# A change to a kernel

A Trainium2 kernel in raw Bass. Each change is traced through the code before it is run; then its result is given, and at the end why.

## The inputs

The reference program's inputs, by name, type and shape:

~~~text
x: float32 [6250, 256]
src: int32 [100000]
dst: int32 [100000]
edge_weight: float32 [100000]
L0_gnn_W0: float32 [256, 256]
L0_gnn_b0: float32 [256]
L0_gnn_g0: float32 [256]
L0_gnn_beta0: float32 [256]
L0_gnn_W1: float32 [256, 256]
L0_gnn_b1: float32 [256]
L0_gnn_g1: float32 [256]
L0_gnn_beta1: float32 [256]
L0_ffn_Wr: float32 [256, 8]
L0_ffn_br: float32 [8]
L0_ffn_ln_g: float32 [8, 256]
L0_ffn_ln_b: float32 [8, 256]
L0_ffn_W1: float32 [8, 256, 1024]
L0_ffn_b1: float32 [8, 1024]
L0_ffn_W2: float32 [8, 1024, 256]
L0_ffn_b2: float32 [8, 256]
L1_gnn_W_self: float32 [256, 256]
L1_gnn_b_self: float32 [256]
L1_gnn_W_msg: float32 [256, 256]
L1_gnn_b_msg: float32 [256]
L1_gnn_ln_gamma: float32 [256]
L1_gnn_ln_beta: float32 [256]
L1_ffn_attention_mask: float32 [8, 1, 1, 512]
L1_ffn_wr: float32 [256, 1]
L1_ffn_br: float32 [1]
L1_ffn_w1: float32 [256, 1024]
L1_ffn_b1: float32 [1024]
L1_ffn_w2: float32 [1024, 256]
L1_ffn_b2: float32 [256]
~~~

## The kernel

This version passes the check below. Parts that the changes do not touch are left out, as marked.

~~~python
from contextlib import ExitStack
import numpy as np
import concourse.bass as bass
from concourse import mybir
ALU = mybir.AluOpType
ACT = mybir.ActivationFunctionType
AX = mybir.AxisListType.X
F32 = mybir.dt.float32
BF16 = mybir.dt.bfloat16
F16 = mybir.dt.float16
U16 = mybir.dt.uint16
I32 = mybir.dt.int32
P = 128
N = 6250
D = 256
KB = D // P
H = 1024
HB = H // P
NT = -(-N // P)
LAST = N - (NT - 1) * P
E = 100000
EC = 784
EROWS = E // EC
ETAIL = E - EROWS * EC
EU = 7
GROUPS = 4
SU = GROUPS * EU
HALF, QUARTERS = 4, 4
CH = EC
PLAN = HALF * QUARTERS
PIECES = -(-(E // P + NT) // (2 * PLAN)) * 2 * PLAN
QW = CH
# ... lines 33 to 39 stand in the diff
PLACED = EC - SENT
MID = EC // 2
EVEN = EROWS // 16 * 16
KEYBITS = 13
NONE = P
LOWBITS = 9
LOW = 1 << LOWBITS
EX = 8
TOP = 2
FT = 256
MOE_TILES = (TOP * N + EX * (FT - 1)) // FT
KEEP = N // 2 - 1
MOD_TILES = -(-KEEP // FT)
MOD_COLS = MOD_TILES * FT // P
EPS = 1e-5
ROUNDS, WAYS = 4, 15
U = 7
STEPS = NT // U
TWICE = 64 + NT
assert CH % SU == 0 and CH * P >= E and BLOCKS * BLOCK == CH and BLOCK < P and CH < 1 << 10
assert PLACED == MID and PLACED % U == 0
assert STEPS * U == NT and MOE_TILES % 2 == 0
class Chain:
    def __init__(self, eng, sem):
        self.eng, self.sem, self.n, self.base = eng, sem, 0, 0
    def done(self, ins):
        ins.then_inc(self.sem, 1)
        self.n += 1
    def settle(self, but=0):
        self.eng.wait_ge(self.sem, self.base + self.n - but)
    def link(self, ins):
        self.done(ins)
        self.settle()
    def enter(self, i, per):
        self.start, self.per, self.base = self.n, per, i * per
    def leave(self, iterations):
        assert self.n - self.start == self.per, (self.n - self.start, self.per)
        self.n, self.base = self.start + iterations * self.per, 0
def gate(eng, sem, value, passed):
    eng.wait_ge(sem, value)
    eng.sem_inc(passed, 1)
def rows(dram, t, n=P):
    return dram[t * P:t * P + n, :]
def tiles(dram, a, b):
    return dram[a * P:b * P, :].rearrange("(t p) d -> p t d", p=P)
class Program:
    def __init__(self, nc, ctx):
        self.nc, self.ctx, self.names, self.stage = nc, ctx, 0, ""
    def sb(self, name, shape, dt=F32, ctx=None):
        return (ctx or self.ctx).enter_context(self.nc.sbuf_tensor(self.stage + name, shape, dt))
    def ps(self, name, shape, ctx):
        return ctx.enter_context(self.nc.psum_tensor(self.stage + name, shape, F32))
    def sem(self, name, ctx):
        return self.nc.alloc_semaphore(self.stage + name)
def sort_edges_and_normalize(p, io, dram):
    nc = p.nc
    with ExitStack() as ctx:
        key = [p.sb(f"key{k}", [P, EC], I32, ctx) for k in range(2)]
        weight = p.edge_weight[:, 0:EC]
        win_i = p.sb("win_i", [P, EC], I32, ctx)
        win = p.sb("win", [P, EC], F16, ctx)
# ... lines 101 to 103 left out
        pos_i = p.sb("pos_i", [P, EC], I32, ctx)
        lane = p.sb("lane", [P, EC], I32, ctx)
        local = p.sb("local_sh", [P, EC], I32, ctx)
        addr = [p.sb("addr0", [P, EC], I32, ctx), p.addr1]
        rec = [p.sb("rec0", [P, EC], I32, ctx)[:], p.rec1[:, :, 0]]
        running, base_i = pos_i[:].bitcast(F32), lane
        before = p.sb("before16", [P, P], F16, ctx)
# ... lines 111 to 116 left out
        fill = room[:, 0:2 * QW].bitcast(I32)
# ... lines 118 to 138 left out
        scatter = Scatter(p, ctx, dram["table0"], addr[0], rec[0].unsqueeze(2))
# ... lines 140 to 178 left out
        def _(act):
# ... lines 180 to 188 left out
            with act.Fori(0, PLACED // U) as i:
# ... lines 190 to 200 left out
        def _(sp):
            def load(out, source, sem):
                for a, b in ((0, EVEN), (EVEN, EROWS)):
                    sp.dma_start(out[a:b, :], source[a * EC:b * EC].rearrange("(p c) -> p c", c=EC)).then_inc(sem, 16)
                sp.dma_start(out[EROWS:EROWS + 1, 0:ETAIL],
                             source[EROWS * EC:E].rearrange("(a c) -> a c", a=1)).then_inc(sem, 16)
# ... lines 207 to 217 left out
            sp.dma_start(xb[0:LAST, NT - 1, :], rows(io["x"], NT - 1, LAST)).then_inc(s_x, 16)
            sp.wait_ge(s_zero, 1)
            zeros = 0
            for name in ("moe_in", "moe_out"):
                flat = dram[name].rearrange("(g r) d -> g (r d)", r=4)
                total = flat.shape[0]
                first = 0 if name.endswith("in") else total - P // 4
                for g in range(first, total, P):
# ... lines 226 to 231 left out
            with nc.allow_non_contiguous_dma("small parameters"):
                for dst, source in p.small:
                    sp.dma_start(dst, source).then_inc(s_small, 16)
# ... lines 235 to 238 left out
        def _(pe):
# ... lines 240 to 258 left out
            def rank(r):
                k, first, end, slots, order = runs[r]
                pe.wait_ge(s_base, k + 1)
                for t in range(NT):
# ... lines 263 to 267 left out
                    for n, out in enumerate([slot] if end - first == MID else [slot[:, 0, :], slot[:, 1, :]]):
                        cols = slice(first + n * MID, first + (n + 1) * MID)
# ... lines 270 to 275 left out
            for k in range(4):
                for kb in range(KB):
# ... lines 278 to 280 left out
                    for jb in range(KB):
                        last = nc.tensor.transpose(psw[n % 2][:, jb * P:(jb + 1) * P],
                                                   wload[:, k, jb, kb * P:(kb + 1) * P], p.ident[:])
                    last.then_inc(s_wT, 1)
# ... lines 285 to 294 left out
            with pe.Fori(0, PLACED // U) as i:
# ... lines 296 to 302 left out
        def _(dve):
            c = Chain(dve, s_dve)
            M = TWICE
            def count(k):
                with dve.Fori(0, STEPS) as i:
# ... lines 308 to 333 left out
            def rank(r):
                k, first, end, slots, order = runs[r]
                def make(t, u):
                    nc.vector.tensor_scalar(mask[:, u, first:end], win[:, first:end], p.iota[:, bass.ds(t, 1)], None,
# ... lines 338 to 343 left out
                with dve.Fori(0, STEPS) as i:
                    for u in range(U):
# ... lines 346 to 348 left out
                        gate(dve, s_pos, NT * r + t + 1, s_seen)
                        out, hit = pos[:, first:end], mask[:, u, first:end].bitcast(U16)
                        if end - first > MID:
# ... lines 352 to 423 left out
            with dve.Fori(0, STEPS) as i:
# ... lines 425 to 436 left out
            with dve.Fori(0, PLACED // U) as i:
                for j in range(U):
                    n = U * i + j
                    dve.wait_ge(s_placed, n + 2)
                    at = bass.ds(n, 1)
                    nc.vector.tensor_scalar(hot[:, j, CH + 2 * P:CH + 3 * P], numbers[:, 0:P], edge_lane[:, at], None,
                                            ALU.is_equal).then_inc(s_lane, 1)
                    nc.vector.tensor_scalar(hot[:, j, 0:CH], numbers, edge_col[:, at], None,
# ... lines 445 to 450 left out
class RowNorm:
    def __init__(self, p, ctx, room=None):
# ... lines 453 to 462 left out
    def take(self, row, t):
        return self.p.nc.vector.bn_stats(self.stats[:, bass.ds(t, 1), :].rearrange("p a s -> p (a s)"), row)
# ... lines 465 to 488 left out
    def apply(self, dve, buf, out):
# ... lines 490 to 492 left out
        with dve.Fori(0, STEPS) as i:
# ... lines 494 to 497 left out
    def apply_rest(self, act, buf, out):
        act.wait_ge(self.s_shift, 1)
        with act.Fori(0, STEPS) as i:
# ... lines 501 to 511 left out
def send_steps(sp, made, dram, buf, sem):
    with sp.Fori(0, STEPS) as i:
# ... lines 514 to 517 left out
class Binning:
    def __init__(self, p, ctx, bins, chunks):
# ... lines 520 to 525 left out
        self.total_i = p.sb(tag + "total_i", [P, bins + 1], I32, ctx)
# ... lines 527 to 538 left out
    def products(self, pe, k, count, s_count):
# ... lines 540 to 542 left out
        nc.tensor.matmul(self.ps[:, 64:64 + B], p.ones[:], self.count[:], start=True, stop=True)
        nc.tensor.matmul(self.ps[0:B, 128:129], self.count[:], p.ones[:, 0:1], start=True, stop=True).then_inc(self.s_sums, 1)
        pe.wait_ge(self.s_whole, k + 1)
        nc.tensor.matmul(self.ps[0:B, 192:193], p.upto[0:B, 0:B], self.full[0:B, B:B + 1],
                         start=True, stop=True).then_inc(self.s_cum, 1)
        pe.wait_ge(self.s_ended, k + 1)
        for a in range(0, self.chunks, 512):
            n = min(512, self.chunks - a)
            last = nc.tensor.matmul(self.psrow[0:1, a:a + n], p.ones[0:B, 0:1], self.ended[0:B, a:a + n],
                                    start=True, stop=True)
        last.then_inc(self.s_row, 1)
    def starts(self, dve, c, k, shift, chunk):
        p, nc, B = self.p, self.p.nc, self.bins
        c.done(nc.vector.memset(self.onesb[:], 1.0))
        c.done(nc.vector.memset(self.total[:], 0.0))
        c.settle()
        dve.wait_ge(self.s_sums, k + 1)
        c.done(nc.vector.tensor_copy(self.start[:], self.ps[:, 0:B]))
        c.done(nc.vector.tensor_scalar(self.total[:, 0:B], self.ps[:, 64:64 + B], float(chunk - 1), None, ALU.add))
        c.done(nc.vector.tensor_scalar(self.total[0:B, B:B + 1], self.ps[0:B, 128:129], float(chunk - 1), None, ALU.add))
        c.settle()
        c.link(nc.vector.tensor_copy(self.total_i[:], self.total[:, 0:B + 1]))
        c.link(nc.vector.tensor_single_scalar(self.total_i[:], self.total_i[:], shift, ALU.arith_shift_right))
        c.link(nc.vector.tensor_copy(self.full[:], self.total_i[:]))
        nc.vector.tensor_tensor_scan(self.cum[:], self.onesb[:], self.full[:, 0:B], 0.0,
                                     ALU.mult, ALU.add).then_inc(self.s_whole, 1)
        dve.wait_ge(self.s_whole, k + 1)
        c.link(nc.vector.tensor_tensor(self.cum[:], self.cum[:], self.full[:, 0:B], ALU.subtract))
        c.link(nc.vector.tensor_scalar(self.cum[:], self.cum[:], float(chunk), -1.0, ALU.mult, ALU.add))
        c.link(nc.vector.tensor_tensor(self.start[:], self.start[:], self.cum[:], ALU.add))
    def table(self, dve, c, k, row):
        p, nc, B, M = self.p, self.p.nc, self.bins, self.chunks
        dve.wait_ge(self.s_cum, k + 1)
        c.link(nc.vector.tensor_copy(self.total[0:B, B + 1:B + 2], self.ps[0:B, 192:193]))
        nc.vector.tensor_scalar(self.ended[0:B, :], p.chunk_no[0:B, 0:M], self.total[0:B, B + 1:B + 2], None,
                                ALU.is_ge).then_inc(self.s_ended, 1)
        dve.wait_ge(self.s_row, k + 1)
        c.link(nc.vector.tensor_scalar(row[0:1, 0:M], self.psrow[0:1, 0:M], float(B - 1), None, ALU.min))
def at_least_one(eng, value, most):
    register = eng.alloc_register()
    eng.reg_alu(register, value, 1, ALU.max)
    return eng.snap(register, min_val=1, max_val=most)
def sum_over_edges(p, source, order, weighted, table, own=None, by_row=None):
    nc, v = p.nc, p.nc.vector
    with ExitStack() as ctx:
        cols = D if weighted else D + 1
        fields = 2 if weighted else 1
        last_slot = SU - 1
        got = p.sb("got", [P, SU + (by_row is not None), cols], F32, ctx)
        onehot = p.sb("onehot", [P, QUARTERS * HALF, P], F32, ctx)
        spare = p.sb("spare", [P, 4], F32, ctx)
        if weighted:
            banks = [p.ps(f"sums{i}", [P, 512], ctx) for i in range(4)]
            sums = [[banks[2 * half + j // 2][:, j % 2 * D:(j % 2 + 1) * D] for j in range(HALF)]
                    for half in range(2)]
        else:
            banks = [p.ps(f"sums{i}", [P, 512], ctx) for i in range(8)]
            sums = [[banks[half * HALF + j][:, 0:cols] for j in range(HALF)] for half in range(2)]
        s = lambda name: p.sem(name, ctx)
        s_got = [s(f"s_got{h}") for h in range(GROUPS)]
        s_added = [s(f"s_added{j}") for j in range(HALF)]
# ... lines 604 to 612 stand in the diff
            own_bias = p.rec1[0:1, 0:D // 2, :].rearrange("a c f -> a (c f)").bitcast(F32)
            ps_flip = [p.ps(f"own_ps_flip{q}", [P, 512], ctx) for q in range(2)]
            ps_own = [p.ps(f"own_ps{q}", [P, 512], ctx) for q in range(2)]
            banks = banks + ps_flip + ps_own
            s_put, s_flip, s_copied, s_own, s_taken, s_kept = (
                s("own_" + x) for x in ("s_put", "s_flip", "s_copied", "s_own", "s_taken", "s_kept"))
        plan = p.plan[0:1, 0:PIECES // PLAN * (PLAN + QUARTERS)].rearrange("a (g v) -> a g v", v=PLAN + QUARTERS)
        freed = p.plan[0:1, PIECES // PLAN * (PLAN + QUARTERS):]
        if table is not None:
            room = p.acc[:].rearrange("p t d -> p (t d)")
            at = 0
            def take(width, of=P, within=None):
                nonlocal at
                at += width
                return room[0:of, at - width:at]
            raw = take(CH * fields).bitcast(I32).rearrange("p (q a) -> p q a", a=fields)
            dense = [take(CH) for k in range(fields)]
            dense_flip = [take(BLOCKS * P, BLOCK) for k in range(fields)]
            chunk, place, above, below = (take(PIECES) for k in range(4))
            reach = [min(BLOCK + NT, PIECES - BLOCK * b) for b in range(BLOCKS)]
            pick = [take(n, BLOCK) for n in reach]
            started = take(PIECES, NT)
            nothing = take(256, 1).bitcast(F16)
            spot = onehot[:].rearrange("p k m -> p (k m)")
            local_i = spot[:, 0:CH].bitcast(I32)
            ended, counts, groups = (spot[0:NT, a:a + n] for a, n in
                                     ((CH, PIECES), (CH + PIECES, P), (CH + PIECES + P, CH // EU)))
            row_i = room[0:1, at:at + PIECES].bitcast(I32)
            at += PIECES
            cell, cell_i = p.sb("cell", [P, 5], F32, ctx), p.sb("cell_i", [P, 2], I32, ctx)
            s_raw, s_dve, s_table, s_dense, s_ended, s_started, s_tiles, s_turned, s_kept_flip, s_low, s_high = (
                s("u_" + x) for x in ("s_raw", "s_dve", "s_table", "s_dense", "s_ended", "s_started", "s_tiles", "s_turned",
                                      "s_kept_flip", "s_low", "s_high"))
            s_pick, s_picked, s_plan, s_placed, s_zeroed = (
                s("u_" + x) for x in ("s_pick", "s_picked", "s_plan", "s_placed", "s_zeroed"))
            early = 2 * fields * CH
            parts = [(0, 512), (512, PIECES)]
            count_row = banks[1][0:1, PIECES - 512:PIECES - 512 + CH // EU]
        block = ctx.enter_context(nc.Block())
        STEP = 2 * PLAN
        STEPE = PIECES // STEP
        PER = STEP // HALF
        assert STEPE > NT // 2
        def over_steps(eng, step):
            if own is None:
                with eng.Fori(0, STEPE) as i:
                    step(i, 0)
            else:
                with eng.Fori(0, NT // 2) as i:
                    step(i, 2)
                for i in range(NT // 2, STEPE):
                    step(i, NT % 2 if i == NT // 2 else 0)
        @block.sync
        def _(sp):
            if table is not None:
                sp.dma_start(raw, table.rearrange("(p q) a -> p q a", p=P)).then_inc(s_raw, 16)
            if by_row is not None and table is not None:
                sp.wait_ge(s_table, 1)
# ... lines 671 to 678 stand in the diff
                    skip_runtime_bounds_check_because="the table counts groups of four pieces, from one up")
                for h in range(GROUPS):
                    if not (isinstance(i, int) and h < 2):
                        sp.wait_ge(s_sum, at_least_one(sp, used[h], PIECES // HALF))
# ... lines 683 to 698 stand in the diff
                    step(i)
        @block.scalar
        def _(act):
            if table is not None:
                for k in range(fields):
                    act.wait_ge(s_turned, k + 1)
                    for a, n, bank in ((0, 512, 6), (512, BLOCKS * P - 512, 7)):
                        nc.scalar.activation(dense_flip[k][:, a:a + n], banks[bank][0:BLOCK, 0:n],
                                             ACT.Copy).then_inc(s_kept_flip, 1)
                def clear(a, b):
                    nc.scalar.activation(room[:, a:b], p.eps[:].to_broadcast([P, b - a]), ACT.Copy,
                                         scale=0.0).then_inc(s_zeroed, 1)
                clear(0, early)
                clear(at, NT * (D + 1))
# ... lines 713 to 725 stand in the diff
                                      source[bass.ds(row[u], 1), :]).then_inc(s_rows[odd], 16)
                if not last:
                    read_list(turn + 1, odd)
            def turns_by_row(turn, last=False):
                for odd in range(2):
                    gate(act, s_free, 2 * GROUPS * turn + (odd - 1) * GROUPS, s_room)
                    read_rows(turn, odd, last)
            if by_row is not None:
                act.wait_ge(s_ready, 1)
                if table is not None:
                    act.wait_ge(s_listed, 16)
                for odd in range(2):
                    read_list(0, odd)
                for odd in range(2):
                    read_rows(0, odd)
                with act.Fori(1, TURNS // 2 - 1) as j:
                    turns_by_row(j)
                turns_by_row(TURNS // 2 - 1, True)
            def step(i, owns):
                for h in range(GROUPS):
                    q = h // 2
                    if h % 2 == 0 and q < owns:
                        nc.scalar.activation(own_row[:, q, :], flat(p.xb[:, bass.ds(2 * i + q, 1), :]),
                                             ACT.Copy).then_inc(s_put, 1)
                    if q < owns:
                        if h % 2 == 0:
                            act.wait_ge(s_flip, 2 * i + q + 1)
                            nc.scalar.activation(own_flip[:, q, :], ps_flip[q][:, 0:D], ACT.Copy).then_inc(s_copied, 1)
                        else:
                            gate(act, s_own, 2 * i + q + 1, s_taken)
                            nc.scalar.activation(flat(p.xb[:, bass.ds(2 * i + q, 1), :]), ps_own[q][:, 0:D],
                                                 ACT.Copy).then_inc(s_kept, 1)
            if own is not None:
                over_steps(act, step)
                act.wait_ge(s_kept, NT)
        @block.gpsimd
        def _(pool):
            if not weighted:
                pool.wait_ge(s_ready, 1)
            if table is not None:
                pool.wait_ge(s_table, 1)
            for g in range(CH // EU):
                if g >= GROUPS:
                    pool.wait_ge(s_free, g - GROUPS + 1)
                for c in range(EU * g, EU * (g + 1) - (by_row is not None and g % GROUPS == GROUPS - 1)):
                    pool.indirect_dma_start(got[:, c % SU, 0:D], None, source,
                                            bass.IndirectOffsetOnAxis(ap=p.edge_row[:, c:c + 1], axis=0)
                                            ).then_inc(s_got[g % GROUPS], 16)
        @block.tensor
        def _(pe):
            if table is not None:
                pe.wait_ge(s_ended, 2)
                for half, (a, b) in enumerate(parts):
                    nc.tensor.matmul(banks[half][:, 0:b - a], p.ones[0:NT, :], ended[:, a:b], start=True, stop=True)
                nc.tensor.matmul(count_row, p.ones[0:NT, 0:1], groups, start=True, stop=True).then_inc(s_tiles, 1)
                def turn(k):
                    for b in range(BLOCKS):
                        last = nc.tensor.transpose(banks[6 + b // 4][0:BLOCK, b % 4 * P:(b % 4 + 1) * P],
                                                   dense[k][:, b * BLOCK:(b + 1) * BLOCK], p.ident[:])
                    last.then_inc(s_turned, 1)
                pe.wait_ge(s_dense, fields)
                turn(0)
                pe.wait_ge(s_started, 2)
                for half, (a, b) in enumerate(parts):
                    last = nc.tensor.matmul(banks[4 + half][:, 0:b - a], counts, ended[:, a:b], start=True, stop=True)
                last.then_inc(s_low, 1)
                pe.wait_ge(s_kept_flip, 2)
                if weighted:
                    turn(1)
# ... lines 795 to 800 left out
                for b in range(BLOCKS):
                    first, end = BLOCK * b, BLOCK * b + reach[b]
                    for k in range(fields):
                        for half, (a, z) in enumerate(parts):
                            lo, hi = max(first, a), min(end, z)
                            if lo < hi:
                                last = nc.tensor.matmul(banks[2 * k + half][:, lo - a:hi - a], dense_flip[k][:, b * P:(b + 1) * P],
                                                        pick[b][:, lo - first:hi - first], start=False,
                                                        stop=(b == BLOCKS - 1 or (half == 0 and end >= z)))
                last.then_inc(s_picked, 1)
                for half, (a, b) in enumerate(parts):
                    last = nc.tensor.matmul(banks[6 + half][:, 0:b - a], counts, started[:, a:b], start=True, stop=True)
                last.then_inc(s_high, 1)
                pe.wait_ge(s_plan, 3)
            pe.wait_ge(s_ready, 1)
            def step(i, owns):
                for k in range(PER):
                    if k % QUARTERS == 0:
                        turn = flat(plan[:, bass.ds(2 * i + k // QUARTERS, 1), :])
                        _, where = nc.values_load_multi_w_load_instructions(
                            turn[:, 0:PLAN], (mybir.EngineType.PE,), min_val=0, max_val=SU - (by_row is None),
                            skip_runtime_bounds_check_because="the plan holds remainders by SU, and SU for the odd slot")
                        _, need = nc.values_load_multi_w_load_instructions(
                            turn[:, PLAN:], (mybir.EngineType.PE,), min_val=0, max_val=CH // EU,
                            skip_runtime_bounds_check_because="the plan counts groups of EU chunks, from one up")
                    pe.wait_ge(s_landed, at_least_one(pe, need[k % QUARTERS], CH // EU))
                    pe.wait_ge(s_onehot, PER * i + k + 1)
                    pe.wait_ge(s_added[HALF - 1], PER * i + k + 1)
                    for j in range(HALF):
                        n = k * HALF + j
                        mm = nc.tensor.matmul(sums[k % 2][j], onehot[:, (k % QUARTERS) * HALF + j, :],
                                              flat(got[:, bass.ds(where[n % PLAN], 1), :]), start=True, stop=True)
                        q = n // (STEP // 2)
                        if n % (STEP // 2) == 3 and q < owns:
                            mm.then_inc(s_sum, 1)
                            pe.wait_ge(s_put, 2 * i + q + 1)
                            for kb in range(KB):
                                last = nc.tensor.transpose(ps_flip[q][:, kb * P:(kb + 1) * P],
                                                           own_row[:, q, kb * P:(kb + 1) * P], p.ident[:])
                            last.then_inc(s_flip, 1)
                        elif j == HALF - 1:
                            mm.then_inc(s_sum, 1)
                        if n % (STEP // 2) == 11 and q < owns:
                            pe.wait_ge(s_copied, 2 * i + q + 1)
                            for kb in range(KB):
                                nc.tensor.matmul(ps_own[q][:, 0:D], own_flip[:, q, kb * P:(kb + 1) * P],
                                                 own_rhs[kb], start=(kb == 0), stop=False)
                            nc.tensor.matmul(ps_own[q][:, 0:D], p.ones[0:1, :], own_bias[:], start=False,
                                             stop=True).then_inc(s_own, 1)
            over_steps(pe, step)
        @block.vector
        def _(dve):
# ... lines 853 to 898 left out
            def plans(c):
# ... lines 900 to 908 left out
                if by_row is not None:
# ... lines 910 to 912 left out
                    c.link(v.scalar_tensor_tensor(out=odd_turn, in0=where, scalar=float(last_slot), in1=odd_turn,
                                                  op0=ALU.is_ge, op1=ALU.mult))
                    c.link(v.tensor_tensor(where, where, odd_turn, ALU.add))
                last = numbers.rearrange("a (g q j) -> a g q j", q=QUARTERS, j=HALF)[:, :, :, HALF - 1]
                quarter = row_i[:, 0:PIECES // HALF].rearrange("a (g q) -> a g q", q=QUARTERS)
                c.link(v.tensor_scalar(quarter, last, 9363.0, None, ALU.mult))
                c.link(v.tensor_single_scalar(quarter, quarter, 16, ALU.arith_shift_right))
                v.tensor_scalar(plan[:, :, PLAN:], quarter, 1.0, None, ALU.add).then_inc(s_plan, 1)
# ... lines 921 to 936 left out
            def build(k, c, built):
                out = onehot[:, k * HALF:(k + 1) * HALF, :]
                number = p.iota[:].unsqueeze(1).to_broadcast([P, HALF, P])
                local = p.edge_local[:, bass.ds(c, HALF)].unsqueeze(2).to_broadcast([P, HALF, P])
                ins = v.tensor_tensor(out, number, local, ALU.is_equal)
                if weighted:
                    ins.then_inc(s_built, 1)
                    dve.wait_ge(s_built, built)
                    weight = p.edge_weight[:, bass.ds(c, HALF)].unsqueeze(2).to_broadcast([P, HALF, P])
# ... lines 946 to 949 left out
            else:
                v.memset(got[:, :, D:D + 1], 1.0).then_inc(s_ready, 1)
            if table is not None:
# ... lines 953 to 960 left out
            if table is None:
# ... lines 962 to 965 left out
            with dve.Fori(0, PIECES // PLAN) as g:
                _, tile_regs = nc.values_load_multi_w_load_instructions(
                    p.tile_of[0][0:1, bass.ds(PLAN * g, PLAN)], (mybir.EngineType.DVE,),
                    min_val=0, max_val=NT - 1,
                    skip_runtime_bounds_check_because="the table counts the tiles that ended, and is cut at NT - 1")
                for k in range(QUARTERS):
                    turn = dve.snap(QUARTERS * g + k + 1)
                    dve.wait_ge(s_sum, turn)
                    for j in range(HALF):
                        if j == 0:
                            dve.wait_ge(s_added[HALF - 1], turn + 1)
                        else:
                            dve.wait_ge(s_added[j - 1], turn)
# ... lines 979 to 981 left out
BANK = [0, 1, 2, 0, 1, 2, 3]
class Project:
# ... lines 984 to 993 left out
    def steps(self, eng, tile):
        with eng.Fori(0, STEPS - 1) as i:
# ... lines 996 to 1002 left out
    def dve(self, dve, c):
        p, n = self.p, len(self.rhs)
        follows = self.then is not None
# ... lines 1006 to 1012 left out
        def tile(t, u, more):
            if u == 0 and follows:
                if isinstance(self.i, int):
# ... lines 1016 to 1028 left out
    def pe(self, pe):
        nc, n = self.p.nc, len(self.rhs)
        def flip(t, u):
            pe.wait_ge(self.s_put, n * t + n)
            pe.wait_ge(self.s_copied, t + 1)
            for k in range(n):
                for kb in range(KB):
                    last = nc.tensor.transpose(self.ps_flip[BANK[u]][:, (k * KB + kb) * P:(k * KB + kb + 1) * P],
                                               self.slots[:, u, k, kb * P:(kb + 1) * P], self.p.ident[:])
            last.then_inc(self.s_flip, 1)
        for t in range(self.FLIP):
            flip(t, t)
        def tile(t, u, more):
# ... lines 1042 to 1045 left out
            for k in range(n):
                for kb in range(KB):
                    last = nc.tensor.matmul(self.ps_out[BANK[u]][:, 0:self.cols],
                                            self.flip[:, u, (k * KB + kb) * P:(k * KB + kb + 1) * P],
                                            self.rhs[k][kb], start=(k + kb == 0), stop=(k == n - 1 and kb == KB - 1))
            last.then_inc(self.s_out, 1)
# ... lines 1052 to 1064 left out
class Scatter:
# ... lines 1066 to 1068 left out
    def run(self, pool, first, end):
        sent, limit = [0] * FLYING, last_index(pool, P * QW - 1)
        for c in range(first, end):
            h = (c - first) // SE % FLYING
            if (c - first) % SE == 0 and sent[h]:
# ... lines 1074 to 1082 left out
def gnn_dense(p, wk, mean_of_edges, row_bias, gamma, beta, func, residual, copy, scatters, left=None):
    nc, v = p.nc, p.nc.vector
    with ExitStack() as ctx:
# ... lines 1086 to 1105 left out
        if scatters is not None:
# ... lines 1107 to 1109 left out
        def _(dve):
# ... lines 1111 to 1127 left out
            def tile(t, u, more):
# ... lines 1129 to 1132 left out
                if residual is not None:
# ... lines 1134 to 1137 left out
                if residual is not None:
                    dve.wait_ge(s_summed, t + 1)
                    if u == 0:
                        if isinstance(pr.i, int):
# ... lines 1142 to 1146 left out
            if residual is not None:
                c.settle()
                norm2.finish(dve, c, shift=left is not None)
                if left is None:
# ... lines 1151 to 1155 left out
        def _(act):
            pr.act(act)
            norm.root(act)
            with act.Fori(0, STEPS) as i:
                for u in range(U):
                    act.wait_ge(s_scaled, U * i + u + 1)
                    out = flat(p.xb[:, bass.ds(U * i + u, 1), :]) if residual is None else active[:, u, :]
                    nc.scalar.activation(out, scaled[:, u, :], func).then_inc(s_active, 1)
            if residual is not None:
                norm2.root(act)
                if left is None:
# ... lines 1167 to 1169 left out
        if scatters is not None:
# ... lines 1171 to 1173 left out
        if residual is None:
# ... lines 1175 to 1178 left out
        else:
            @block.sync
            def _(sp):
                sp.wait_ge(pr.s_taken, NT + 3)
                for u in range(U):
                    sp.dma_start(old[:, u, :], rows(residual, u)).then_inc(s_old[u], 16)
                with sp.Fori(0, STEPS - 2) as i:
# ... lines 1186 to 1188 left out
                for u in range(U):
# ... lines 1190 to 1192 left out
                    sp.dma_start(old[0:n, u, :], rows(residual, t, n)).then_inc(s_old[u], 16)
def route_to_experts(p):
    nc, v = p.nc, p.nc.vector
    with ExitStack() as outer:
# ... lines 1197 to 1219 left out
        with ExitStack() as ctx:
# ... lines 1221 to 1223 left out
            first = p.sb("r_first", [P, NT], F32, ctx)
# ... lines 1225 to 1230 left out
            def wide(ap):
                return ap.unsqueeze(2).to_broadcast([P, NT, EX])
# ... lines 1233 to 1240 left out
            def _(dve):
# ... lines 1242 to 1252 left out
                for k, hot in enumerate((hot0, hot1)):
# ... lines 1254 to 1256 left out
                    c.link(v.tensor_reduce(first[:], tmp[:], AX, ALU.min))
                    c.link(v.tensor_tensor(hot[:], expert[:], wide(first[:]), ALU.is_equal))
# ... lines 1259 to 1313 left out
def combine(p, source, choices, share, norm, sent, normed):
    nc, v = p.nc, p.nc.vector
    with ExitStack() as ctx:
        got = p.sb("c_got", [P, U, TOP, D], F32, ctx)
# ... lines 1318 to 1322 left out
        def _(dve):
            c = Chain(dve, s_dve)
            for i in range(STEPS):
                for u in range(U):
# ... lines 1327 to 1329 left out
                    for k in range(choices - 1):
                        c.link(v.scalar_tensor_tensor(out=x, in0=got[:, u, k, :], scalar=share[:, k, t:t + 1],
                                                      in1=x, op0=ALU.mult, op1=ALU.add))
                    k = choices - 1
                    v.scalar_tensor_tensor(out=x, in0=got[:, u, k, :], scalar=share[:, k, t:t + 1],
# ... lines 1335 to 1349 left out
        def _(pool):
            for t in range(NT):
                if t >= U:
                    pool.wait_ge(s_used, t - U + 1)
                for k in range(choices):
                    pool.indirect_dma_start(got[:, t % U, k, :], None, source,
# ... lines 1356 to 1362 left out
def ffn(p, source, result, count, weights, experts, func, scatters):
    nc, v = p.nc, p.nc.vector
    W1, W2, b1, b2 = weights
    with ExitStack() as ctx:
# ... lines 1367 to 1387 left out
        if scatters is not None:
# ... lines 1389 to 1393 left out
        def over_tiles(eng, tile):
            for t in range(2):
                tile(t, t, 0, count)
            with eng.Fori(0, pairs) as i:
# ... lines 1398 to 1401 left out
        def expert(eng, t):
            return eng.value_load(p.tile_plan[0:1, bass.ds(t, 1), 0], min_val=0, max_val=EX - 1)
        @block.sync
        def _(sp):
            x_dram = source.rearrange("(t p c) d -> t p c d", p=P, c=2)
            y_dram = result[0:count * FT, :].rearrange("(t p c) d -> t p c d", p=P, c=2)
            def at(ap, t):
                return ap[bass.ds(t, 1)].rearrange("a p c d -> (a p) c d")
            def load_x(t, k):
                sp.dma_start(xin[:, k, :, :], at(x_dram, t)).then_inc(s_x[k], 16)
            def plan(t, n):
                _, values = nc.values_load_multi_w_load_instructions(
                    p.tile_plan[0:1, bass.ds(t, n), :].rearrange("a n v -> a (n v)"), (mybir.EngineType.SP,),
                    min_val=0, max_val=EX - 1,
                    skip_runtime_bounds_check_because="the plan holds expert numbers below EX and zeros and ones")
# ... lines 1417 to 1438 left out
            if experts:
                (third,) = plan(2, 1)
                gate(sp, s_up, UPS, s_seen)
                load_w1(0, *third)
            def tile(t, k, uses, left):
# ... lines 1444 to 1446 left out
                gate(sp, s_down, t + 1, s_seen)
# ... lines 1448 to 1453 left out
                sp.dma_start(at(y_dram, t), y[:, k, :, :]).then_inc(s_out[k], 16)
            ahead = (count - 4) // 2
            with sp.Fori(0, ahead) as i:
# ... lines 1457 to 1463 left out
        def _(pe):
            def flip(t, k, uses):
                pe.wait_ge(s_x[k], 16 * uses + 16)
                for blk in range(2):
                    for kb in range(KB):
                        last = nc.tensor.transpose(ps_x[k][:, kb, blk * P:(blk + 1) * P],
                                                   xin[:, k, blk, kb * P:(kb + 1) * P], p.ident[:])
                last.then_inc(s_flip, 1)
            def up(t, k, uses, j, first=False):
# ... lines 1473 to 1476 left out
                if j % 2 == 0 and not first:
# ... lines 1478 to 1483 left out
            def down(t, k, uses, j):
                wk = k if experts else 0
                if j == 0:
                    if not (isinstance(uses, int) and uses == 0):
# ... lines 1488 to 1500 left out
            for j in range(HB):
                up(0, 0, 0, j, first=True)
# ... lines 1503 to 1524 left out
        def _(dve):
# ... lines 1526 to 1539 left out
            def tile(t, k, uses, left):
# ... lines 1541 to 1545 left out
                if not (isinstance(uses, int) and uses == 0):
# ... lines 1547 to 1551 left out
        if scatters is not None:
# ... lines 1553 to 1555 left out
def modulate_half(p, pair, out, wr, weights):
    nc, v = p.nc, p.nc.vector
    with ExitStack() as outer:
# ... lines 1559 to 1563 left out
        with ExitStack() as ctx:
# ... lines 1565 to 1589 left out
            def _(sp):
# ... lines 1591 to 1602 left out
                sp.dma_start(rows(out, NT - 1, LAST), p.acc[0:LAST, NT - 1, 0:D]).then_inc(s_kept, 16)
        with ExitStack() as ctx:
            bits, sign, part = (p.sb("h_" + n, [P, NT], I32, ctx) for n in ("bits", "sign", "part"))
# ... lines 1606 to 1623 left out
            at, num, goal, over, start = (cell[:, k:k + 1] for k in range(5))
# ... lines 1625 to 1649 left out
            def _(dve):
                c = Chain(dve, s_dve)
                wi = weight.bitcast(I32)
# ... lines 1653 to 1676 left out
                def search(r, values, first):
                    c.link(v.memset(at, first))
                    for n in range(ROUNDS):
                        step = float((WAYS + 1) ** (ROUNDS - 1 - n))
                        c.link(v.tensor_scalar(steps_up[:], p.iota[:, 1:WAYS + 1], step, at, ALU.mult, ALU.add))
                        c.link(v.tensor_tensor(many[:], values.unsqueeze(1).to_broadcast([P, WAYS, NT]),
                                               steps_up[:].unsqueeze(2).to_broadcast([P, WAYS, NT]), ALU.is_ge))
# ... lines 1684 to 1687 left out
                        c.link(v.scalar_tensor_tensor(out=at, in0=over, scalar=step, in1=at, op0=ALU.mult,
                                                      op1=ALU.add))
                    v.tensor_scalar(hit[:], values, at, None, ALU.is_gt, ALU.add, accum_out=num).then_inc(s_n, 1)
# ... lines 1691 to 1693 left out
                c.done(v.tensor_scalar(above[:], high[:], at, None, ALU.is_gt))
                c.done(v.tensor_scalar(tie[:], high[:], at, None, ALU.is_equal))
# ... lines 1696 to 1700 left out
                c.done(v.tensor_scalar(scan[:], low[:], at, None, ALU.is_gt))
                c.settle()
                c.link(v.tensor_tensor(above[:], above[:], scan[:], ALU.add))
                v.tensor_scalar(tie[:], low[:], at, None, ALU.is_equal).then_inc(s_n, 1)
# ... lines 1705 to 1728 left out
                for i in range(STEPS):
                    t = slice(U * i, U * i + U)
                    c.done(v.tensor_tensor(column_hot[:, t, :], p.iota[:, 0:MOD_COLS].unsqueeze(1).to_broadcast([P, U, MOD_COLS]),
                                           high[:, t].unsqueeze(2).to_broadcast([P, U, MOD_COLS]), ALU.is_equal))
                    c.done(v.tensor_tensor(lane_hot[:, t, :], p.iota[:].unsqueeze(1).to_broadcast([P, U, P]),
                                           low[:, t].unsqueeze(2).to_broadcast([P, U, P]), ALU.is_equal))
                    c.settle()
                    v.tensor_tensor(carried[i], column_hot[:, t, :].unsqueeze(2).to_broadcast([P, U, 5, MOD_COLS]),
                                    five[:, t, :].unsqueeze(3).to_broadcast([P, U, 5, MOD_COLS]), ALU.mult).then_inc(s_hot, 1)
# ... lines 1738 to 1748 left out
        with ExitStack() as ctx:
            def held(t):
                room, at = (p.xb, t) if t < 12 else (p.acc, t - 12)
                return room[:].rearrange("p t d -> p (t d)")[:, 4 * D * at:4 * D * (at + 1)].rearrange(
# ... lines 1753 to 1781 left out
            def _(pe):
                def flip(t):
                    pe.wait_ge(s_x[t], 32)
                    for blk in range(2):
                        for kb in range(KB):
                            last = nc.tensor.transpose(ps_x[t % 2][:, kb, blk * P:(blk + 1) * P],
                                                       held(t)[:, blk, 0, kb * P:(kb + 1) * P], p.ident[:])
                    last.then_inc(s_flip, 1)
# ... lines 1790 to 1860 left out
def build(nc, io, out):
    dram = {name: nc.dram_tensor(name, shape, dt).ap() for name, shape, dt in (
        ("table0", (P * QW, 1), I32), ("row_list", (TURNS * P,), I32), ("table1", (P * QW, 2), I32), ("xn", (NT * P, D), F32),
# ... lines 1864 to 1866 left out
    with ExitStack() as ctx:
        p = Program(nc, ctx)
        p.ident, p.before, p.upto, p.ones, p.iota = (p.sb(n, [P, P]) for n in ("ident", "before", "upto", "ones", "iota"))
# ... lines 1870 to 1872 left out
        p.edge_row = p.sb("edge_row", [P, CH], I32)
        p.edge_local, p.edge_weight = (p.sb(n, [P, PIECES + PLAN]) for n in ("edge_local", "edge_weight"))
        p.addr1, p.rec1 = p.sb("addr1", [P, EC], I32), p.sb("rec1", [P, EC, 2], I32)
        p.place_i, p.share = p.sb("place_i", [P, TOP, NT], I32), p.sb("share", [P, TOP, NT])
# ... lines 1877 to 1883 left out
        p.tile_of = [p.sb("tile_of", [1, PIECES], I32)]
        p.plan, p.bounds = p.sb("plan", [P, PIECES // PLAN * (PLAN + QUARTERS) + CH // EU], I32), p.sb("bounds", [P, 2, 2])
# ... lines 1886 to 1897 left out
        for name, row in row_params.items():
            source = io[name].rearrange("d a -> (d a)") if name == "L1_ffn_wr" else io[name]
            p.small.append((row[:], source.partition_broadcast(P)))
# ... lines 1901 to 1905 left out
        stage("sum0", sum_over_edges, dram["xn"], 0, False, dram["table0"], None, by_row=dram["row_list"])
        stage("gnn0", gnn_dense, 0, True, row_params["L0_gnn_b0"], row_params["L0_gnn_g0"],
              row_params["L0_gnn_beta0"], ACT.Silu, None, dram["h1"], (0, EC // 8))
        stage("sum1", sum_over_edges, dram["h1"], 0, False, None, by_row=dram["row_list"])
# ... lines 1910 to 1922 left out
def kernel(**inputs):
# ... lines 1924 to 1927 left out
    for name in INS:
        a = np.ascontiguousarray(inputs[name])
        arrays[f"in_{name}"] = a
        io[name] = nc.dram_tensor(f"in_{name}", a.shape, mybir.dt.from_np(a.dtype), kind="ExternalInput").ap()
# ... lines 1932 to 1935 left out
~~~

## The check

Each version is built for the chip and then run in the instruction-level simulator with its race detector on. The run must end, and the outputs must be finite and agree with the reference within bounds. A version can fail by a data race, a semaphore race, a deadlock, NaN or inf, wrong values, a read of memory that it has not written, or a refusal by the build. The simulator fills memory that was never written with NaN and refuses most reads of bytes that still belong to an earlier tile.

## Change 1, to the kernel above

~~~diff
--- before.py
+++ after.py
@@ -33,7 +33,9 @@
 BLOCK = 112
 BLOCKS = CH // BLOCK
 TURNS = CH // SU
-ROW_BATCH = 8
+ROW_BATCH = 16
+BY_ACT = P // 2
+BY_SP = P - BY_ACT
 SE = 7
 FLYING = 7
 SENT = 392
@@ -604,9 +606,10 @@
         s_ready, s_built, s_onehot, s_sum = s("s_ready"), s("s_built"), s("s_onehot"), s("s_sum")
         s_landed, s_free = s("s_landed"), s("s_free")
         if by_row is not None:
-            numbers_in = p.sb("row_numbers", [1, 2, P], I32, ctx)
-            s_listed, s_room = s("s_listed"), s("s_room")
-            s_numbers, s_rows = ([s(f"{name}{odd}") for odd in range(2)] for name in ("s_numbers", "s_rows"))
+            act_numbers, sp_numbers = p.sb("act_numbers", [1, 2, BY_ACT], I32, ctx), p.sb("sp_numbers", [1, 2, BY_SP], I32, ctx)
+            s_listed, s_room, s_known = s("s_listed"), s("s_room"), s("s_known")
+            s_act_list, s_sp_list, s_rows = ([s(f"{name}{odd}") for odd in range(2)]
+                                             for name in ("s_act_list", "s_sp_list", "s_rows"))
         if own is not None:
             own_rhs, own_biases = own
             own_row, own_flip = p.sb("own_row", [P, 2, D], F32, ctx), p.sb("own_flip", [P, 2, D], F32, ctx)
@@ -671,8 +674,23 @@
                 sp.dma_start(by_row.rearrange("(c p) -> p c", p=P),
                              p.edge_row[:].rearrange("p (c u) -> p c u", u=SU)[:, :, SU - 1],
                              allow_slow_non_contiguous=True).then_inc(s_listed, 16)
+                sp.wait_ge(s_listed, 16)
             if table is not None:
                 sp.wait_ge(s_plan, 3)
+            def read_list(turn, odd):
+                sp.dma_start(sp_numbers[:, odd, :], by_row[bass.ds(2 * P * turn + odd * P + BY_ACT, BY_SP)].unsqueeze(0)
+                             ).then_inc(s_sp_list[odd], 16)
+            def read_rows(turn, odd, quarter):
+                if quarter == 0:
+                    gate(sp, s_sp_list[odd], 16 * turn + 16, s_known)
+                first = quarter * ROW_BATCH
+                _, row = nc.values_load_multi_w_load_instructions(
+                    sp_numbers[:, odd, first:first + ROW_BATCH], (mybir.EngineType.SP,),
+                    min_val=0, max_val=NT * P - 1, skip_runtime_bounds_check_because="they are rows of the source")
+                for u in range(ROW_BATCH):
+                    at = BY_ACT + first + u
+                    sp.dma_start(got[at:at + 1, last_slot + odd, 0:D],
+                                 source[bass.ds(row[u], 1), :]).then_inc(s_rows[odd], 16)
             def step(i, rows_in=None):
                 _, used = nc.values_load_multi_w_load_instructions(
                     freed[:, bass.ds(GROUPS * i, GROUPS)], (mybir.EngineType.SP,), min_val=0, max_val=PIECES // HALF,
@@ -683,16 +701,30 @@
                         sp.sem_inc(s_free, 1)
                     if h == GROUPS - 1 and by_row is not None:
                         sp.wait_ge(s_got[h], 16 * (EU - 1) * i + 16 * (EU - 1))
-                        turn, odd = rows_in
+                        turn, odd, last = rows_in
                         gate(sp, s_rows[odd], 16 * P * turn + 16 * P, s_landed)
                     else:
                         gate(sp, s_got[h], 16 * EU * i + 16 * EU, s_landed)
+                    if by_row is not None:
+                        turn, odd, last = rows_in
+                        if h < 2:
+                            read_rows(turn, odd, 2 + h)
+                            if h == 1 and not last:
+                                read_list(turn + 1, odd)
+                        elif not (last and odd):
+                            read_rows(turn + odd, 1 - odd, h - 2)
             if by_row is not None:
                 for odd in range(2):
-                    step(odd, (0, odd))
-                with sp.Fori(1, TURNS // 2) as j:
+                    read_list(0, odd)
+                for quarter in range(2):
+                    read_rows(0, 0, quarter)
+                for odd in range(2):
+                    step(odd, (0, odd, False))
+                with sp.Fori(1, TURNS // 2 - 1) as j:
                     for odd in range(2):
-                        step(sp.snap(2 * j + odd), (j, odd))
+                        step(sp.snap(2 * j + odd), (j, odd, False))
+                for odd in range(2):
+                    step(TURNS - 2 + odd, (TURNS // 2 - 1, odd, True))
             else:
                 step(0)
                 with sp.Fori(1, TURNS) as i:
@@ -713,13 +745,13 @@
                 act.wait_ge(s_placed, 1)
                 clear(early, at)
             def read_list(turn, odd):
-                act.dma_start(numbers_in[:, odd, :], by_row[bass.ds(2 * P * turn + odd * P, P)].unsqueeze(0)
-                              ).then_inc(s_numbers[odd], 16)
+                act.dma_start(act_numbers[:, odd, :], by_row[bass.ds(2 * P * turn + odd * P, BY_ACT)].unsqueeze(0)
+                              ).then_inc(s_act_list[odd], 16)
             def read_rows(turn, odd, last=False):
-                gate(act, s_numbers[odd], 16 * turn + 16, s_room)
-                for first in range(0, P, ROW_BATCH):
+                gate(act, s_act_list[odd], 16 * turn + 16, s_room)
+                for first in range(0, BY_ACT, ROW_BATCH):
                     _, row = nc.values_load_multi_w_load_instructions(
-                        numbers_in[:, odd, first:first + ROW_BATCH], (mybir.EngineType.Activation,),
+                        act_numbers[:, odd, first:first + ROW_BATCH], (mybir.EngineType.Activation,),
                         min_val=0, max_val=NT * P - 1, skip_runtime_bounds_check_because="they are rows of the source")
                     for u in range(ROW_BATCH):
                         act.dma_start(got[first + u:first + u + 1, last_slot + odd, 0:D],
~~~

### Trace

1. Hunks, in diff order.
- Constants: `ROW_BATCH` 8 to 16; new `BY_ACT = 64`, `BY_SP = 64`.
- Declarations in `sum_over_edges`: `numbers_in` becomes `act_numbers` and `sp_numbers`, each [1, 2, 64] I32; `s_numbers` becomes `s_act_list` and `s_sp_list`; `s_known` is new.
- Sync, before `step`: a new `sp.wait_ge(s_listed, 16)`, plus SP versions of `read_list` and `read_rows` that write `got[64..127, 27 or 28, 0:D]` and increment `s_rows`.
- Sync, inside `step`: `rows_in` gains `last`, and row reads follow each `h`.
- Sync, calls: two lists and two quarters up front; steps 0 and 1; `Fori(1, TURNS // 2 - 1)`; then two unrolled steps `TURNS - 2 + odd`.
- Scalar: list and rows cut to the first 64 partitions.

2. Constants. `CH = 784`, `SU = 28`, so `TURNS = 28` and `TURNS // 2 = 14`. `EU = 7`, `GROUPS = 4`, 112 groups in all. SP covers 4 quarters of 16 rows, partitions 64 to 127; ACT covers `range(0, 64, 16)`, partitions 0 to 63. Together that is 128 DMAs per turn, 16 each, which agrees with the unchanged `gate(sp, s_rows[odd], 16 * P * turn + 16 * P, s_landed)`.

3. Who writes `sp_numbers` before it is read? `read_list(0, odd)` fills both halves, and `gate(sp, s_sp_list[odd], 16 * turn + 16, s_known)` stands at quarter 0 of every turn. The source `by_row` is written by the DMA counted in `s_listed`, and SP now waits for its full 16. The Trainium skill's DMA page says that only the full increment means the data has landed, and that a DMA reading what another wrote needs that wait; it is there. In a stage with `table is None` the list remains from the earlier stage. `sp_numbers[:, odd]` is refilled at h == 1, after quarter 3 has been loaded into registers by the same SP. Closed.

4. Row order on SP. Step 0: quarters 0 and 1 of (0, even) are issued before it, quarters 2 and 3 after h = 0 and 1, and the `s_rows[0]` gate at h = 3 follows all four. After h = 2 and 3, `read_rows(turn + odd, 1 - odd, h - 2)` issues quarters 0 and 1 of turn 1 into slot 28. Step 1 finishes it, then starts (1, even), slot 27, for turn 2. Step 26 has `last` true, odd 0: it still starts (13, 1). Step 27 starts nothing. Each turn gets its four quarters exactly once.

5. Could SP overwrite a slot still being multiplied? At step T, h = 2, SP writes the slot of turn T+1, last used by turn T-1, group 4T-1. The wait before it is `s_sum` against `used[2] = freed[4T+2]`. The path without `by_row` has `step(0)` releasing two groups and later steps four each, so entry n there pays for group n-2. Entry 4T+2 would then cover group 4T, beyond 4T-1. The lines that fill `freed` are left out, so this rests on that other path; as far as printed, it closes.

6. `s_rows` with two producers: could ACT's rows for the next use of a slot satisfy SP's wait for the current one? ACT waits for `2 * GROUPS * turn + (odd - 1) * GROUPS` on `s_free`, which for the turn after next is 4(T+1). That value comes only after SP has passed the h = 3 gate of step T. Closed. The destinations are disjoint in partitions. The memset writes column D only, while SP writes 0:D, so SP's lack of an `s_ready` wait is harmless.

7. The unrolled last steps. What does an integer `i` change in `step`? The unchanged line is `if not (isinstance(i, int) and h < 2):`, guarding both `sp.wait_ge(s_sum, ...)` and `sp.sem_inc(s_free, 1)`. So the guard drops the increments for h = 0 and 1 whenever `i` is a Python int. The question is whether the total of `s_free` still suffices.

8. Old count. Steps 0 and 1 are ints: two increments each, 4 in all. `Fori(1, 14)` covers steps 2 to 27 through `sp.snap(2 * j + odd)`, not an int: 26 × 4 = 104. Total 108. Pool's demand is `pool.wait_ge(s_free, g - GROUPS + 1)`; for g = 111 that is 108. The match is exact, with no slack. At step 2, h = 0, the count becomes 5 and group 8 needs 5, exact again.

9. New count.
- Steps 0 and 1 give 4.
- `Fori(1, 13)` has j = 1 to 12, steps 2 to 25: 24 × 4 = 96. After step 25, `s_free` = 100.
- At step 25, h = 3, group 103 needs 100, which is met.
- Then `step(TURNS - 2 + odd, ...)` passes i = 26, an int. At h = 0 the guard is false, so there is no wait and no increment; `s_free` stays 100.
- SP goes on to `gate(sp, s_got[h], 16 * EU * i + 16 * EU, s_landed)` with h = 0: 16 × 7 × 27 = 3024, which needs the 27th group of residue 0, namely g = 104.
- Pool, before group 104, waits for `s_free >= 101`.

10. Could another line supply the missing increment? The only printed increment of `s_free` is SP's `sem_inc`; ACT's gate on `s_free` increments `s_room`. The DVE block is partly left out, but the exact old balance, 108 against 108 and 5 against 5, leaves no need for a second source, and an extra early increment would release slots too soon. Could 3024 on `s_got[0]` be reached without group 104? Pool gives 7 increments of 16 per group of residue 0; 26 groups give 2912. No.

11. The consequence. Pool waits on SP's increment, and SP waits on Pool's gathers. PE needs `s_landed` for group 104 and stops; DVE stops behind PE's `s_sum`; ACT's last turn for odd needs `s_free >= 104`, also never reached. Had step 26 been passed, h = 2 would have brought 101, but SP never reaches it. The cycle exists on every schedule.

12. Remaining places. SP register use grows: 16 row values per batch beside 4 `used` values and the bounds. PE already loads 16 and 4 per half step, so the batch size is not new in kind; ACT's old loop loaded 32 batches in a body, so registers must be recycled. The semaphore count grows by a few names. SBUF stays at 256 elements of I32 over the two number buffers. The DMAs are plain single-row HBM loads, legal from SP. None of this shows a refusal.

13. Weighing. Split, order and landing counts hold. The certain fault is the peeled pair of final steps: integer indices 26 and 27 meet a guard meant for the first steps, so `s_free` stops at 100 while Pool needs 101. The forecast is a hang in the first `by_row` stage, at turn 26, before any output is compared.

Verdict before the run: it deadlocks (chance of passing: 3 in 100).

### Result

The version deadlocked.

~~~text
DeadlockException: Deadlock detected!
simulate(): machine quiescent with 5 timeline(s) still parked — deadlock:
  Core 0: SP waits for PL, PL waits for SP.
  The program has branches, so an instruction said to be still to come may never run.
  Core 0: SP is stuck at I-5157 (EventSemaphore, just before kernel.py:687): sum0_s_got0 (Sem115) is 2912 and must be >= 3024. PL I-10874 (DMACopy, kernel.py:803) would add 16, but comes 1 instruction after I-10873, where PL is stuck; 13 more instructions would add to it.
  Core 0: PL is stuck at I-10873 (RegisterMove, just before kernel.py:803): sum0_s_free (Sem128) is 100 and must be >= 101. SP I-5391 (EventSemaphore, just before kernel.py:687) would add 1, but comes 69 instructions after I-5157, where SP is stuck; 3 more instructions would add to it.
  Core 0: DVE is stuck at I-11673 (RegisterAlu, just before kernel.py:1012): sum0_s_sum (Sem126) is 193 and must be >= 194. PE I-11173 (Matmult, kernel.py:863) adds 1 on each pass of its loop, and PE is stuck in that loop at I-11180; 7 more instructions would add to it.
  Core 0: PE is stuck at I-11180 (RegisterAlu, just before kernel.py:863): sum0_s_landed (Sem127) is 104 and must be >= 105. SP I-5157 (EventSemaphore, just before kernel.py:687) would add 1, but SP is stuck at it; 7 more instructions would add to it.
  ... the rest is left out
~~~

## Trying a fix

Step 9 of the trace found it: SP at sum0_s_got0 2912 of 3024 is step 26, h = 0, and PL at sum0_s_free 100 of 101 is group 104. A repair must confine the `isinstance(i, int)` guard to steps 0 and 1. No other printed guard changes meaning.

~~~diff
--- before.py
+++ after.py
@@ -697,5 +697,5 @@
                     skip_runtime_bounds_check_because="the table counts groups of four pieces, from one up")
                 for h in range(GROUPS):
-                    if not (isinstance(i, int) and h < 2):
+                    if not (isinstance(i, int) and i < 2 and h < 2):
                         sp.wait_ge(s_sum, at_least_one(sp, used[h], PIECES // HALF))
                         sp.sem_inc(s_free, 1)
~~~

Steps 26 and 27 now wait and increment at every h, so `s_free` runs 4 + 96 + 8 = 108, which is what group 111 needs; group 104 gets its 101. Steps 0 and 1 and the path without `by_row` keep their counts. Two risks remain: SP's early row writes rest on left-out `freed` lines, and four more calls of `at_least_one` take registers. The release order matches the passing version, so a pass is likely. Chance of passing: 84 in 100.

The patched version passed the check.

The run confirms the count: 4 + 96 + 8 = 108. The patched version was not run on a chip. The patch cures the fault and keeps the change whole: the later steps wait and release at h = 0 and 1, as they do in the kernel above. "A repair must confine" is too strong: an index kept out of Python-int form for the last two steps, as `sp.snap` gives inside the loop, also keeps their releases. The pass does not prove the left-out lines that fill `freed`.

## Why change 1 failed

The rule is in the code: each `pool.wait_ge(s_free, g - GROUPS + 1)` needs its increment from SP before SP waits for that group's gathers. The skip at h = 0 and 1 is sound only for steps that owe Pool no release there.

Before the change `sp.snap` kept every later step out of the guard. A chip would hang too (not run): the code closes the cycle, and the Trainium skill's page on debugging hangs lists unsatisfiable semaphore waits as a cause.

The trace in hindsight. The forecast was right. Steps 7 to 9 decided it, and their counts hold.

Step 10 has a clause that is too broad: "an extra early increment would release slots too soon". An increment that follows its own `s_sum` wait need not: the path without `by_row` adds 2 + 27 × 4 = 110, two more than Pool's last wait needs. The finding did not need that clause.

Step 5 rested on the left-out lines that fill `freed` and borrowed the other path's alignment. With `by_row`, entry n makes `s_free` n - 3 from step 2 on, which pays for group n - 4. Counted so, entry 4T+2 pays only for group 4T-2, one short of 4T-1, so SP's early write is safe only if the value in that entry covers more than the release it pays for. The pass of the patched version makes that likely, without proving it. The pass also closes, for the simulator, the questions of steps 3, 4, 6 and 12 about the lists, the split, the landing counts and the build.

To carry over. When loop trips are peeled into Python-int calls, check each `isinstance(i, int)` guard inside the body for first-trip meaning, and recount the semaphore increments that it skips against each wait that needs them, in order: a total that is right at the end does not help a wait that comes before its increment. The rule comes from this code.
